# A change to a kernel

A Trainium2 kernel in raw Bass for eight cores. Each change is traced through the code before it is run; then its result is given, and at the end why.

## The inputs

From the reference program:

~~~python
kernel_name = 'mk_hybrid_d1_jaxref_1024_317c5b'
~~~

The reference program's inputs, by name, type and shape, before any split over the cores:

~~~text
L0_attn_a_x: float32 [8, 2048, 1024]
L0_attn_a_q_proj_weight: float32 [1024, 1024]
L0_attn_a_k_proj_weight: float32 [1024, 1024]
L0_attn_a_v_proj_weight: float32 [1024, 1024]
L0_attn_a_o_proj_weight: float32 [1024, 1024]
L0_attn_b_Wq: float32 [1024, 1024]
L0_attn_b_Wv: float32 [1024, 1024]
L0_attn_b_Wg: float32 [1024, 1024]
L0_attn_b_Wo: float32 [1024, 1024]
L0_attn_b_beta: float32 [16]
L0_attn_b_ln_gamma: float32 [1024]
L0_attn_b_ln_beta: float32 [1024]
L0_ffn_gw1: float32 [256, 1024]
L0_ffn_gb1: float32 [256]
L0_ffn_gw2: float32 [8, 256]
L0_ffn_gb2: float32 [8]
L0_ffn_qWm: float32 [1024, 1024]
L0_ffn_qU: float32 [8, 1024, 16]
L0_ffn_qS: float32 [8, 16]
L0_ffn_qV: float32 [8, 16, 1024]
L0_ffn_qb: float32 [1024]
L0_ffn_kWm: float32 [1024, 1024]
L0_ffn_kU: float32 [8, 1024, 16]
L0_ffn_kS: float32 [8, 16]
L0_ffn_kV: float32 [8, 16, 1024]
L0_ffn_kb: float32 [1024]
L0_ffn_vWm: float32 [1024, 1024]
L0_ffn_vU: float32 [8, 1024, 16]
L0_ffn_vS: float32 [8, 16]
L0_ffn_vV: float32 [8, 16, 1024]
L0_ffn_vb: float32 [1024]
L0_ffn_oWm: float32 [1024, 1024]
L0_ffn_oU: float32 [8, 1024, 16]
L0_ffn_oS: float32 [8, 16]
L0_ffn_oV: float32 [8, 16, 1024]
L0_ffn_ob: float32 [1024]
~~~

## The kernel

This version passes the check below. Parts that the changes do not touch are left out, as marked.

~~~python
import numpy as np
import ml_dtypes
import concourse.bass as bass
import concourse.mybir as mybir
from concourse.bass_utils import run_bass_kernel_spmd
F32 = mybir.dt.float32
BF16 = mybir.dt.bfloat16
AF = mybir.ActivationFunctionType
ALU = mybir.AluOpType
AX = mybir.AxisListType
D = 1024
T = 2048
ND = 8
NT = 16
NP = 8
DH = 64
CH = 512
EPS = 1e-5
ASCALE = float(DH) ** -0.5
NRING = 6
FFN = ("f1", "f2")
class Grp:
    def __init__(self, kind, L, args, n, w, by="v", source=None):
        self.kind, self.L, self.args = kind, L, args
        self.n, self.w, self.by, self.source = n, w, by, source
        self.done_k = None
        self.f = self.rel = self.bank = None
        self.before = None
class Cyc:
    def __init__(self, g, tk, last):
        self.g, self.tk, self.last = g, tk, last
        self.tiles = []
        self.pv = self.dn = None
class Att:
    def __init__(self, L, h, p, n):
        self.L, self.h, self.p = L, h, p
        self.n = n
        self.gi = None
class Plan:
    def __init__(self):
        self.steps = []
        self.at = {}
# ... lines 43 to 51 left out
        self.norms = []
    def step(self, *a):
        self.steps.append(a)
    def count(self, name, key=None, n=1):
        self.cnt[name] = self.cnt.get(name, 0) + n
        if key is not None:
            self.at[key] = self.cnt[name]
        return self.cnt[name]
    def delay(self, d, key, *a):
        self.later.append((self.tick + d, key, a))
    def flush(self, upto=None, key=None):
        keep = []
        for due, k, a in self.later:
            if (upto is not None and due <= upto) or (key is not None and k == key):
                self.special(a)
            else:
                keep.append((due, k, a))
        self.later = keep
    def special(self, a):
# ... lines 71 to 75 left out
        if a[0] == "ln2":
            L, t = a[1:]
            if L in ("a", "b"):
                self.count("pr", ("pr", L, t))
                self.step("pr", L, t)
            if t + 3 < NT:
                self.xl(L, t + 3)
    def advance(self):
        self.tick += 1
        self.flush(upto=self.tick)
    def begin(self, grp):
        bank = self.banks[self.turn % len(self.banks)]
        self.turn += 1
        grp.bank = bank
        grp.before = self.bank_user.get(bank)
        self.bank_user[bank] = grp
        self.nf += 1
        grp.f = self.nf
        self.at[("f", grp.kind, grp.L) + grp.args] = grp.f
    def atoms(self, grp, i0, i1):
        if i0 == 0:
            if grp.kind == "T":
                self.flush(key=("ln", grp.L, grp.args[0]))
            self.begin(grp)
        self.step("F", grp, i0, i1)
        if i1 == grp.n:
            if grp.by == "v":
                self.nv += 1
                grp.rel = self.nv
                self.at[("v", grp.kind, grp.L) + grp.args] = grp.rel
            else:
                self.na += 1
                grp.rel = self.na
                self.at[("a", grp.kind, grp.L) + grp.args] = grp.rel
            self.step("fe", grp)
            self.after(grp)
    def after(self, grp):
        L, k, a = grp.L, grp.kind, grp.args
        if k == "K":
            self.count("sq", ("sqk", L) + a)
# ... lines 116 to 122 left out
        elif k == "O" and a[1] == 1:
            t = a[0]
            self.step("xs", L, t)
            if L != "f2":
                self.norm(L, t)
            elif t + 3 < NT:
                self.xl(L, t + 3)
        elif k == "EV" and a[1] == 1:
# ... lines 131 to 134 left out
        elif k in ("EK", "EQ") and a[-1] == 1:
            self.raw_next(L, grp.rel)
    def raw_next(self, L, rel):
        if self.raws[L]:
            self.step("rl", L, self.raws[L].pop(0), "evicted", rel)
    def xl(self, L, t):
        if L in FFN:
            self.count("ob", ("ob", L, t))
        self.step("xl", L, t)
    def norm(self, L, t):
        self.count("ln1", ("ln1", L, t))
        self.step("ln1", L, t)
        self.delay(1, ("ln", L, t), "rs", L, t)
        self.delay(2, ("ln", L, t), "ln2", L, t)
    def dense(self, items):
        for it in items:
            if isinstance(it, Grp):
                self.atoms(it, 0, it.n)
                self.advance()
            else:
                self.do(it)
    def do(self, st):
        self.step(*st)
    def snap(self):
        return (self.nf, self.nv, self.na)
def build_plan():
    P = Plan()
    def o_items(L, tiles, by="v"):
        out = []
        for i, t in enumerate(tiles):
            if t == 0:
                out += [("xl", L, x) for x in range(3)]
            out.append(Grp("O", L, (t, 0), ND, 1.0))
            if L != "f2" and i > 1:
                out.append(Grp("T", L, (tiles[i - 2],), ND, 0.35, by))
            out.append(Grp("O", L, (t, 1), ND, 1.0))
        if L != "f2":
            out += [Grp("T", L, (x,), ND, 0.35, by) for x in tiles[-2:]]
        return out
    def f_pre(L):
        done = ("f", "Q", "a", 1, NP - 1, 1) if L == "f1" else ("f", "bg", "b", 3, 7)
        for key in ("Uv", "Uk", "Uq", ("V", 6), ("V", 7)):
            P.step("rl", L, key, "projected", done)
        P.step("vb", L, done)
    def kq_items(L, h, p, k_ch):
        out = []
        ek, eq = [], []
        if L in FFN:
            if k_ch and p + 1 < NP:
                ek = [Grp("EK", L, (p + 1, i), 4, 0.35) for i in range(2)]
# ... lines 185 to 193 left out
        nq = Grp("NQ", L, (h, p), 2, 1.0, source=qs[1])
        for g in nk + [nq]:
            P.at[("nid", g.kind, L) + g.args] = len(P.norms)
            P.norms.append(g)
        if len(ks) == 4:
            out += ks[:3] + [nk[0], ks[3]] + ek[:1] + [qs[0]] + ek[1:] + [nk[1], qs[1], nq] + eq
        elif len(ks) == 2:
            out += ks + [qs[0], nk[0], qs[1], nq]
        else:
            out += qs + [nq] + eq
        return out
    def do(st):
        if st[0] == "xl":
            P.xl(st[1], st[2])
        elif st[0] == "wl":
            P.count("wl" + st[2], st)
            P.step("wl", st)
        elif st[0] == "f_pre":
            f_pre(st[1])
        else:
            P.step(*st)
    P.do = do
    def needs(g):
        k, L, a = g.kind, g.L, g.args
        if k in ("K", "Q") and L in FFN:
            return [("E" + k, L) + ((a[0], 1) if k == "K" else (a[0], a[1], 1))]
        if k == "K" and a[1] >= 2 or k == "Q" and a[0] == 1:
            return [("T", "x", NT - 1)]
        if k == "EK":
            return [("K", L, a[0] - 1, 3)]
        if k == "EQ":
            return [("Q", L, 0, NP - 1, 1) if a[:2] == (1, 0) else ("Q", L, a[0], a[1] - 1, 1)]
        if k == "V":
            return [("T", "x", a[0])]
        if k == "T" and L != "x":
            return [("O", L, a[0] + 2, 0) if a[0] < 6 else ("O", L, 7, 1)]
        return []
    def attention(L, h, jobs):
        P.banks, P.turn = [7], 0
        P.step("att_on", P.nv, P.na)
        if h == 1:
            P.at[("base", L)] = P.nf
        causal = L == "a"
        cyc = []
        for p in range(NP):
            n = 8 * h + 8 if causal else NT
            g = Att(L, h, p, n)
            P.ng += 1
            g.gi = P.ng
            P.at[("att", L, h, p)] = g.gi
            for tk in range(n):
                c = Cyc(g, tk, tk == n - 1)
                for cl in range(2):
                    j = tk - 8 * h - 4 * cl
                    s = 128 * j if causal and j > 0 else 0
                    if s < CH:
                        P.nt += 1
                        c.tiles.append((cl, s, causal and j >= 0, P.nt))
                P.ncy += 1
                c.pv = P.ncy
                P.at[("cyc", P.nt)] = c
                for (_, _, _, ti) in c.tiles:
                    P.at[("tile", ti)] = c
                cyc.append(c)
        per = len(cyc) // NP
        queue, pre = [], []
        for items, by in jobs:
            for it in items:
                if isinstance(it, Grp):
                    late = 6 if it.kind in ("EK", "EQ") else 0
                    queue.append((it, min(by * per - 2 + late, len(cyc) - 1), (by - 1) * per, pre))
                    pre = []
                else:
                    pre.append(it)
        rest = pre
        wleft = [sum(it.w * it.n for it, b, _, _ in queue if b <= k) for k in range(len(cyc))]
        done_w = 0.0
        credit = 0.0
        cur, ai = None, 0
        def ready(e, k):
            it, early = e[0], e[2]
            if it.kind == "Q" and k < early:
                return False
            if it.source is not None:
                return it.source.done_k is not None and k >= it.source.done_k + 2
            return all(("f",) + key in P.at for key in needs(it))
        def run(e, k, a1):
            nonlocal cur, ai, done_w, credit
            it = e[0]
            if cur is None:
                for st in e[3]:
                    P.do(st)
                cur, ai = e, 0
            P.atoms(it, ai, a1)
            credit -= (a1 - ai) * it.w
            done_w += (a1 - ai) * it.w
            ai = a1
            if ai == it.n:
                it.done_k = k
                queue.remove(e)
                cur, ai = None, 0
        def first(k, small):
            for e in queue:
                if (e[0].n * e[0].w <= 3.0) == small:
                    if not ready(e, k):
                        return None
                    return e
            return None
        def fill(k, wide):
            e = cur
            if e is None and credit > (3.0 if wide else 6.0):
                e = first(k, False)
            if e is None and credit > 0:
                e = first(k, True)
            if e is not None:
                run(e, k, e[0].n)
        def overdue(k):
            while cur is not None or any(e[1] <= k for e in queue):
                e = cur or next(e for e in queue if e[1] <= k)
                run(e, k, e[0].n)
        pend = []
        def close(c):
            P.nd += 1
            for x in pend:
                x.dn = P.nd
            P.step("D", list(pend))
            pend.clear()
            if not c.last:
                return
            if h == 1 and L == "a" and c.g.p < 6:
                P.step("rl", "f1", ("V", c.g.p), "scored", c.pv)
            if h == 1 and L == "f1":
                P.step("bw", c.g.p, c.pv)
            P.flush(key="gn")
            P.step("ge", c.g, c)
            P.count("cx", ("cx", L, h, c.g.p))
            for i in range(10):
                P.delay(1 + i * min(c.g.n - 2, 10) // 10, "gn", "gn", c.g, i)
        def values(k):
            P.step("PV", cyc[k])
            pend.append(cyc[k])
        for k, c in enumerate(cyc):
            P.step("S", c)
            P.step("E", c)
            if any(m for _, _, m, _ in c.tiles):
                for (_, _, m, ti) in c.tiles:
                    if m:
                        P.count("mk", ("mk", ti))
                P.step("mk", c)
            rate = 0.0
            for k2 in range(k, len(cyc)):
                need = wleft[k2] - done_w
                if need > 0:
                    rate = max(rate, need / (k2 - k + 1))
            credit = min(credit, 10.0) + rate
            if k % 2:
                fill(k, True)
            elif k > 0:
                wide = rate > 4.5
                values(k - 2)
                if wide:
                    fill(k, True)
                values(k - 1)
                if not wide:
                    fill(k, False)
                close(cyc[k - 1])
                if wide:
                    fill(k, True)
            if any(e[1] <= k for e in queue):
                overdue(k)
            P.advance()
        values(len(cyc) - 2)
        values(len(cyc) - 1)
        close(cyc[-1])
        P.flush(key="gn")
        overdue(len(cyc))
        for st in rest:
            P.do(st)
    def second_half(L, k_ch):
        out = o_items(L, list(range(8)))
        at_ = [i for i, g in enumerate(out) if isinstance(g, Grp) and g.kind == "O" and g.args[1] == 0]
        jobs = [(kq_items(L, 1, 1, k_ch), 1)]
        if L == "a":
            out.insert(at_[NP - 2], ("f_pre", "f1"))
        for p in range(2, NP):
            jobs.append((out[at_[p - 2] if p > 2 else 0:at_[p - 1]] + kq_items(L, 1, p, k_ch), p))
        jobs.append((out[at_[NP - 2]:], NP))
        attention(L, 1, jobs)
    P.banks, P.turn = [7, 0, 1, 2, 3], 0
    do(("wl", "a", "K", 0, 0))
    do(("wl", "a", "Q", 0, 0))
    for t in range(3):
        P.xl("x", t)
    def do_x(st):
        if st[0] == "norm":
            P.norm("x", st[1])
        else:
            do(st)
    P.do = do_x
    kq = {(g.kind,) + g.args: g for g in kq_items("a", 0, 0, (0, 1)) if isinstance(g, Grp)}
    items = [("norm", 0), ("norm", 1)]
    for t in range(8):
# ... lines 396 to 404 left out
    P.flush(upto=P.tick + 5)
    late = {}
    for t in range(8, NT):
        x = [Grp("T", "x", (8,), ND, 0.35)] if t == 8 else []
        if t < NT - 2:
            x += [("norm", t + 2)]
        if t + 1 < NT:
            x.append(Grp("T", "x", (t + 1,), ND, 0.35))
        late[t] = x + [Grp("V", "a", (t, 0), ND, 1.0), Grp("V", "a", (t, 1), ND, 1.0)]
    jobs = []
    for p in range(2, NP):
        with_p = [8, 9] if p == 2 else [p + 7]
        x = kq_items("a", 0, p, (0, 1))
        for t in with_p:
            x = x[:4] + late[t] + x[4:] if t == with_p[-1] else late[t] + x
        jobs.append((x, p))
    jobs.append((late[NT - 1] + kq_items("a", 1, 0, (2, 3)), NP))
    attention("a", 0, jobs)
    P.flush(upto=P.tick + 5)
    do(("wl", "a", "O", 0, 0))
    second_half("a", (2, 3))
    P.flush(upto=P.tick + 5)
    def o_dense(L, tiles):
        its = o_items(L, tiles, "a")
        for g in its[:4]:
            P.atoms(g, 0, ND - 1)
        for g in its[:4]:
            P.atoms(g, ND - 1, ND)
            P.advance()
        P.dense(its[4:])
        P.flush(upto=P.tick + 5)
    def tail(L):
        P.banks, P.turn = [7, 0, 1, 2, 3], 0
        P.step("att_off", P.nt, P.nv)
        o_dense(L, list(range(8, NT)))
    def ffn(L):
        seq = [x for p in range(NP) for x in (("K", 0, p), ("Q", 0, p))] + [("Q", 1, 0), ("Q", 1, 1)]
        for p in range(1, NP):
            if p + 1 < NP:
                seq.append(("Q", 1, p + 1))
        P.raws[L] = seq
        if L == "f2":
            f_pre(L)
        P.step("f_load", L, P.ncy, P.nd)
# ... lines 449 to 465 left out
        items += [Grp("EQ", L, (0, 0, i), 4, 0.35) for i in range(2)]
        for m in range(NT):
            items += [Grp("V", L, (m, j), ND, 1.0) for j in range(2)]
        eo = [[Grp("EO", L, (blk, j), 1, 1.0) for j in range(2)] for blk in range(ND)]
        for it in kq_items(L, 0, 0, (0, 1, 2, 3)):
            items.append(it)
            if it.kind in ("K", "Q") and eo:
                items += eo.pop(0)
        for x in eo:
            items += x
        P.dense(items)
        P.flush(upto=P.tick + 5)
        jobs = []
        for p in range(1, NP):
            jobs.append((kq_items(L, 0, p, (0, 1, 2, 3)), p))
        jobs.append((kq_items(L, 1, 0, ()), NP))
        attention(L, 0, jobs)
        P.flush(upto=P.tick + 5)
        second_half(L, ())
        P.flush(upto=P.tick + 5)
    def b_layer():
# ... lines 487 to 489 left out
        P.banks, P.turn = [7, 0, 1, 2, 3, 4, 5, 6], 0
        def bap(c, d):
            P.count("ba", ("ba", c, d))
            P.step("bap", c, d)
        for c in range(4):
            o = {}
            if c >= 1:
                its = o_items("b", list(range(4 * c - 4, 4 * c)))
                n_o = [i for i, g in enumerate(its) if isinstance(g, Grp) and g.kind == "O" and g.args[1] == 0]
                o = {3: its[:n_o[1]], 4: its[n_o[1]:n_o[2]], 6: its[n_o[2]:n_o[3]], 7: its[n_o[3]:]}
            for d in range(ND):
# ... lines 501 to 506 left out
            if c == 3:
                for blk in range(6):
                    P.step("rl", "f2", ("V", blk), "projected", ("f", "bq", "b", 3, 7))
            P.dense([Grp("bs", "b", (c, 0), ND, 1.0), Grp("bs", "b", (c, 1), ND, 1.0)])
            P.step("bst", c)
# ... lines 512 to 521 left out
    def b_tail():
        o_dense("b", list(range(12, NT)))
# ... lines 524 to 528 left out
def _mk_consts():
    identb = np.eye(128, dtype=np.float32).astype(ml_dtypes.bfloat16)
    ones = np.ones((128, 128), dtype=ml_dtypes.bfloat16)
    p = np.arange(128)[:, None]
    f = np.arange(128)[None, :]
    tri = (f >= p).astype(np.float32)
    tri2 = np.concatenate([tri, tri], axis=1).astype(ml_dtypes.bfloat16)
    selp = np.zeros((128, 8), dtype=np.float32)
    for q in range(128):
        selp[q, q // 16] = 1.0
    return dict(IDENTB=identb, ONES=ones, TRI=tri2, SELP=selp)
ARENA = {"x": ("XB", None), "a": ("XA", "XB"), "f1": ("XB", "XA"),
         "b": ("XA", "XB"), "f2": ("XB", "XA")}
NEXT = {"x": "a", "a": "f1", "f1": "b", "b": "f2"}
SRC = {"x": "xin", "a": "xin", "f1": "Xs", "b": "Xs", "f2": "Xs"}
DST = {"a": "Xs", "f1": "Xs", "b": "Xs", "f2": "y"}
class Eng:
    def __init__(self, eng):
        self.e = eng
        self.seen = {}
    def wait_ge(self, sem, v):
        if v and v > self.seen.get(sem.name, 0):
            self.seen[sem.name] = v
            self.e.wait_ge(sem, v)
def build_program():
    nc = bass.Bass("TRN2", target_bir_lowering=False)
    P = build_plan()
    at = P.at
    dr = {}
    def din(name, shape, dtype=F32):
        dr[name] = nc.dram_tensor(name, shape, dtype, kind="ExternalInput")
# ... lines 560 to 583 left out
    dr["y"] = nc.dram_tensor("y", [T, D], F32, kind="ExternalOutput")
    dr["Xs"] = nc.dram_tensor("Xs", [T, D], F32, kind="Internal")
    def sb(name, shape, dt):
        return nc.alloc_sbuf_tensor(name, shape, dt)
    XA = sb("XA", [128, 16384], BF16)
    XB = sb("XB", [128, 16384], BF16)
    KT = sb("KT", [128, 16384], BF16)
    VT = sb("VT", [128, 16384], BF16)
    W1 = sb("W1", [128, 8192], BF16)
    ARE = {"XA": XA, "XB": XB}
    IDENTB = sb("IDENTBs", [128, 128], BF16)
    ONES = sb("ONESs", [128, 128], BF16)
    TRI = sb("TRIs", [128, 256], BF16)
    SELP = sb("SELPs", [128, 8], F32)
    CST = sb("CST", [128, 64], F32)
    FBQ, FBK = CST[:, 0:8], CST[:, 8:16]
    GB1, GB2 = CST[:, 16:18], CST[:, 18:26]
    FS = CST[:, 26:30]
    BETA, GAM, BET = CST[:, 30:38], CST[:, 38:46], CST[:, 46:54]
    EPSC = CST[:, 54:55]
    GW2 = sb("GW2s", [128, 16], F32)
    LAM = sb("LAM", [128, 8], F32)
    CAR = sb("CAR", [128, 8], F32)
    SM = sb("SM", [128, 96], F32)
    PWR = sb("PWR", [128, 2], F32)
    NEGC = sb("NEGC", [128, 16], F32)
    KMX = sb("KMX", [128, 32], F32)
    ONESF = sb("ONESF", [128, 1], F32)
    STT = [sb(f"STT{i}", [128, 12], F32) for i in range(2)]
    MV = [sb(f"MV{i}", [128, 2], F32) for i in range(2)]
    RSD = [sb(f"RSD{i}", [128, 2], F32) for i in range(2)]
    MISC = sb("MISC", [128, 29 * 1024], BF16)
    mo = [0]
    def misc(n):
        a = MISC[:, mo[0]:mo[0] + n]
        mo[0] += n
        return a
    RING = [misc(1024) for _ in range(NRING)]
    QT = [misc(1024) for _ in range(2)]
    KS = misc(1024)
    QS = misc(1024)
    RAWB = [misc(2048) for _ in range(2)]
    RAW = [a.bitcast(F32) for a in RAWB]
    LVT = {x: misc(1024) for x in "kqv"}
    LU = {x: misc(1024) for x in "kqv"}
    LVT["o"], LU["o"] = LVT["v"], LU["v"]
    SQ = misc(2048)
    DN = misc(1024).bitcast(F32)
    PVF = [misc(1024).bitcast(F32) for _ in range(2)]
    RB = [misc(1024).bitcast(F32) for _ in range(2)]
    OB = misc(2048).bitcast(F32)
# ... lines 635 to 637 left out
    ACC = {"a": MISC[:, 17408:19456].bitcast(F32), "b": MISC[:, 20480:22528].bitcast(F32)}
    YB = [[MISC[:, i * 4096 + d * 512:i * 4096 + (d + 1) * 512] for d in range(ND)]
          for i in range(2)]
    YQ = [MISC[:, 8192 + d * 512:8192 + (d + 1) * 512] for d in range(ND)]
    ST = [MISC[:, 12288 + i * 1024:12288 + (i + 1) * 1024].bitcast(F32) for i in range(2)]
    BM = [MISC[:, 14336 + i * 1024:14336 + (i + 1) * 1024].bitcast(F32) for i in range(4)]
    Z1 = [MISC[:, 18432 + i * 1024:18432 + (i + 1) * 1024].bitcast(F32) for i in range(2)] + PVF
    GT = [[VT[:, 8192 + i * 4096 + d * 512:8192 + i * 4096 + (d + 1) * 512]
           for d in range(ND)] for i in range(2)]
    BW = {"bv": KT[:, 0:8192], "bq": KT[:, 8192:16384], "bg": VT[:, 0:8192]}
    PSD = [nc.alloc_psum_tensor(f"psd{i}", [128, 1024], F32) for i in range(2)]
    PSX = [nc.alloc_psum_tensor(f"psx{i}", [128, 512], F32) for i in range(4)]
    BK = [PSD[0][:, 0:512], PSD[0][:, 512:1024], PSD[1][:, 0:512], PSD[1][:, 512:1024],
          PSX[0][:], PSX[1][:], PSX[2][:], PSX[3][:]]
    PVB = [BK[4], BK[5]]
    DENB = BK[6]
    def xcol(name, dt, t0, n):
        o = (t0 // 1024) * 8192 + dt * 1024 + t0 % 1024
        return ARE[name][:, o:o + n]
    def xt(L, dt, t0, n):
        return xcol(ARENA[L][0], dt, t0, n)
    def ctx(L, dt, t0, n):
        return xcol(ARENA[L][1], dt, t0, n)
    def scratch(L, t):
        if L == "x":
            return XB, 8192
        if L == "b" and t < 8:
            return XB, 8192
        return ARE[ARENA[L][0]], 0
    def xo(L, t):
        a, base = scratch(L, t)
        base += (t % 3) * 2048
        return a[:, base:base + 2048].bitcast(F32)
    def xn(L, t):
        a, base = scratch(L, t)
        base += 6144 + (t % 2) * 1024
        return a[:, base:base + 1024]
# ... lines 675 to 678 left out
    vFE, vGE, vCX, vLN, vXN, vPR, vGT, vBS, vBA, vSF = (
        sem("v_grp"), sem("v_pvout"), sem("v_ctx"), sem("v_stat"), sem("v_xn"), sem("v_pool"),
        sem("v_gate"), sem("v_bst"), sem("v_bap"), sem("v_self"))
# ... lines 682 to 686 left out
           "Q": [sem("d_wq0"), sem("d_wq1")]}
# ... lines 688 to 699 left out
    NCO = 16 * len(consts)
    dv = {}
    n = {"xl": [0] * 3, "xs": [0] * 3}
    for st in P.steps:
# ... lines 704 to 719 left out
    for st in P.steps:
# ... lines 721 to 731 left out
    def rawplace(L, s_):
        if s_ < 2:
            return RAW[s_]
        if s_ < 5:
            o = 8192 + (s_ - 2) * 2048
            return ARE[ARENA[L][1]][:, o:o + 2048].bitcast(F32)
        return KT[:, (s_ - 5) * 2048:(s_ - 4) * 2048].bitcast(F32)
    def raw(key):
        return rawplace(key[0], rawslot[key])
    def vbias(L):
        return ARE[ARENA[L][1]][:, 8192 + 3 * 2048:16384].bitcast(F32)
    NGV, NGA = 16, 3
    def gate_v(L, n_):
        return (at[("gate", L)] - 1) * NGV + n_
    with nc.Block("main") as blk:
        @blk.tensor
        def _(t_):
# ... lines 749 to 751 left out
            def operands(g):
                L, a, k = g.L, g.args, g.kind
                if g.before is not None:
                    if g.before.by == "v":
                        t.wait_ge(vFE, g.before.rel)
                    else:
                        t.wait_ge(aGE, g.before.rel)
                if k in ("V", "K", "Q", "bv", "bq", "bg"):
                    prev = {"a": "x", "f1": "a", "b": "f1", "f2": "b"}[L]
                    hi = {"V": lambda: a[0], "K": lambda: 4 * a[1] + 3,
                          "Q": lambda: 8 * a[0] + 4 * a[2] + 3}.get(k, lambda: 4 * a[0] + 3)()
# ... lines 763 to 774 left out
                elif k in ("K", "Q"):
                    if L in FFN:
                        e = "E" + k
                        key = ("v", e, L, a[0], 1) if k == "K" else ("v", e, L, a[0], a[1], 1)
# ... lines 779 to 811 left out
            def atom(g, i):
                L, a, k, o = g.L, g.args, g.kind, BK[g.bank]
                st, sp = i == 0, i == g.n - 1
                if k == "V":
# ... lines 816 to 818 left out
                if k == "K":
                    p, ch = a
                    w = KS if L in FFN else KS2[(at[("wl", L, "K", ch // 2, p)] - 1) % 2]
                    return mm(o, w[:, i * 128:(i + 1) * 128], xt(L, i, ch * CH, CH), start=st, stop=sp)
                if k == "Q":
                    h, p, cl = a
                    w = QS if L in FFN else QS2[(at[("wl", L, "Q", h, p)] - 1) % 2]
                    return mm(o, w[:, i * 128:(i + 1) * 128],
                              xt(L, i, h * 1024 + cl * CH, CH), start=st, stop=sp)
                if k in ("NK", "NQ"):
                    b = (at[("nid", k, L) + a] % 2) * 1024 + i * CH
                    return mm(o, ONES[:], SQ[:, b:b + CH], start=st, stop=sp)
                if k == "EV" or k == "EO":
                    b, j = a
                    x = "v" if k == "EV" else "o"
                    return mm(o, LVT[x][:, b * 128:(b + 1) * 128], LU[x][:, j * 512:(j + 1) * 512],
                              start=st, stop=sp)
                if k == "EK" or k == "EQ":
                    x = "k" if k == "EK" else "q"
                    p = a[0] if k == "EK" else a[1]
                    b = 4 * a[-1] + i
                    return mm(o[:, i * 128:(i + 1) * 128], LVT[x][:, b * 128:(b + 1) * 128],
                              LU[x][:, p * 128:(p + 1) * 128], start=True, stop=True)
                if k == "O":
                    tt, j = a
# ... lines 844 to 857 left out
            for st in P.steps:
                if st[0] == "F":
# ... lines 860 to 862 left out
                    for i in range(st[2], st[3]):
                        if g.kind in ("bv", "bq", "bg") and g.args[0] == 0 and i == 0:
                            if g.kind == "bg":
                                t.wait_ge(dBG, 16 * ND)
                            else:
                                t.wait_ge(dBW[g.args[1]], 32)
                        if g.kind == "O" and g.L == "b":
                            t.wait_ge(vBA, at[("ba", g.args[0] // 4, i)])
                        elif g.kind == "O" and i == ND - 1:
                            t.wait_ge(vCX, at[("cx", g.L, g.args[0] // 8, NP - 1)])
                        ins = atom(g, i)
                    if st[3] == g.n:
                        ins.then_inc(sFL, 1)
                elif st[0] == "att_on":
                    t.wait_ge(vFE, st[1])
                    t.wait_ge(aGE, st[2])
                elif st[0] == "att_off":
                    t.wait_ge(aEX, st[1])
                    t.wait_ge(vFE, st[2])
                elif st[0] == "b_begin":
                    t.wait_ge(vCX, at[("cx", "f1", 1, NP - 1)])
                elif st[0] == "S":
                    c = st[1]
                    g = c.g
                    L, h, p = g.L, g.h, g.p
                    t.wait_ge(vFE, at[("v", "Q", L, h, p, 1)])
                    t.wait_ge(vFE, at[("v", "K", L, p, c.tk // 4)])
                    ks = KT[:, p * 2048 + c.tk * 128:p * 2048 + (c.tk + 1) * 128]
                    q = QT[g.gi % 2]
                    for (cl, s, _, ti) in c.tiles:
                        if ti > 2:
                            t.wait_ge(aEX, ti - 2)
                        pd = PSD[(ti - 1) % 2]
                        mm(pd[:, s:CH], ks[0:64, :], q[0:64, cl * CH + s:(cl + 1) * CH],
                           start=True, stop=True, tile_position=(0, 0))
                        mm(pd[:, CH + s:2 * CH], ks[64:128, :], q[64:128, cl * CH + s:(cl + 1) * CH],
                           start=True, stop=True, tile_position=(64, 0)).then_inc(sSC, 1)
                elif st[0] == "PV":
                    c = st[1]
                    g = c.g
                    if c.tk == 0:
                        t.wait_ge(vGE, g.gi - 1)
                        t.wait_ge(vFE, max(at[("v", "V", g.L, m, j)]
                                           for m in range(g.n) for j in range(2)))
                    va = VT[:, c.tk * 1024 + g.p * 128:c.tk * 1024 + (g.p + 1) * 128]
                    for (cl, s, msk, ti) in c.tiles:
                        t.wait_ge(aEX, ti)
                        if msk:
                            t.wait_ge(gMK, at[("mk", ti)])
                        r = RING[(ti - 1) % NRING]
                        lastk = c.tk == g.n - 1 - (4 if (g.L == "a" and cl == 0) else 0)
                        mm(PVB[cl][0:64, s:CH], va[:, 0:64], r[:, s:CH],
                           start=(c.tk == 0), stop=lastk, tile_position=(0, 0))
                        ins = mm(PVB[cl][64:128, s:CH], va[:, 64:128], r[:, CH + s:2 * CH],
                                 start=(c.tk == 0), stop=lastk, tile_position=(0, 64))
                    ins.then_inc(sPV, 1)
                elif st[0] == "D":
                    for c in st[1]:
                        g = c.g
                        for (cl, s, _, ti) in c.tiles:
                            r = RING[(ti - 1) % NRING]
                            lastk = c.tk == g.n - 1 - (4 if (g.L == "a" and cl == 0) else 0)
                            for hd in range(2):
                                q0 = 64 * cl + 32 * hd
                                ins = mm(DENB[q0:q0 + 32, s:CH], ONES[:, 0:32],
                                         r[:, hd * CH + s:(hd + 1) * CH],
                                         start=(c.tk == 0), stop=lastk, tile_position=(0, q0))
                    ins.then_inc(sDN, 1)
                elif st[0] == "gate":
                    L = st[1]
                    src = "a" if L == "f1" else "b"
                    t.wait_ge(dGL, 32 * at[("gl", L)])
                    t.wait_ge(vFE, st[2])
                    t.wait_ge(aGE, st[3])
                    t.wait_ge(vGE, st[4])
                    t.wait_ge(vSF, 2)
                    t.wait_ge(gPR, at[("pr", src, NT - 1)])
                    for dt in range(ND):
                        ins = mm(BK[4][:, 16 + dt:17 + dt], ACC[src][:, dt * 128:(dt + 1) * 128], ONESF[:],
                                 start=True, stop=True)
                    ins.then_inc(sGA, 1)
                    t.wait_ge(vGT, gates[0] * NGV + 1)
                    for i in range(2):
                        for dt in range(ND):
                            ins = mm(BK[4][:, i:i + 1], GW1[:, dt * 256 + i * 128:dt * 256 + (i + 1) * 128],
                                     SM[:, dt:dt + 1], start=(dt == 0), stop=(dt == ND - 1))
                    ins.then_inc(sGA, 1)
                    t.wait_ge(aGT, gates[0] * NGA + 2)
                    for i in range(2):
                        ins = mm(BK[5][:, 0:8], SM[:, 8 + i:9 + i].broadcast_to([128, 128]),
                                 GW2[:, i * 8:(i + 1) * 8], start=(i == 0), stop=(i == 1))
                    ins.then_inc(sGA, 1)
                    gates[0] += 1
        @blk.scalar
        def _(s_):
            s = Eng(s_)
            gates = [0]
            nself = [0]
            s_.dma_start(IDENTB[:], dr["IDENTB"][:]).then_inc(dID, 16)
# ... lines 962 to 964 left out
            for st in P.steps:
                if st[0] == "E":
# ... lines 967 to 969 left out
                    sc = ASCALE if g.L == "a" else 1.0
                    col = (g.gi - 1) % 16
                    for (cl, q0, _, ti) in c.tiles:
                        s.wait_ge(sSC, ti)
                        if ti > NRING:
                            o = at[("tile", ti - NRING)]
                            s.wait_ge(sPV, o.pv)
                            s.wait_ge(sDN, o.dn)
                        pd = PSD[(ti - 1) % 2][:].rearrange("p (a n) -> p a n", a=2)[:, :, q0:CH]
                        r = RING[(ti - 1) % NRING].rearrange("p (a n) -> p a n", a=2)[:, :, q0:CH]
                        s_.activation(r, pd, AF.Exp, bias=NEGC[:, col:col + 1],
                                      scale=sc).then_inc(aEX, 1)
                elif st[0] == "fe" and st[1].by == "a":
                    g = st[1]
                    L, a = g.L, g.args
                    s.wait_ge(sFL, g.f)
                    if g.kind == "T":
                        nx = NEXT[L]
                        src = BK[g.bank].bitcast(BF16).rearrange("p (a n) -> p a n", a=ND)
# ... lines 989 to 991 left out
                        s_.copy(dst, src).then_inc(aGE, 1)
                    elif g.kind == "bg":
                        c, d = a
                        if c >= 2:
# ... lines 996 to 1020 left out
                elif st[0] == "gate":
                    L = st[1]
# ... lines 1023 to 1030 left out
        def _(v_):
# ... lines 1032 to 1036 left out
            def chain(ins):
                nself[0] += 1
                ins.then_inc(vSF, 1)
            def join():
                v.wait_ge(vSF, nself[0])
            chain(v_.memset(EPSC, EPS))
            chain(v_.memset(ONESF[:], 1.0))
            for st in P.steps:
                if st[0] == "att_on":
                    v.wait_ge(dCO, NCO)
                if st[0] == "fe" and st[1].by == "v":
                    g = st[1]
                    L, a, k, o = g.L, g.args, g.kind, BK[g.bank]
                    v.wait_ge(sFL, g.f)
                    if k == "V":
                        m, j = a
                        dst = VT[:, m * 1024 + j * 512:m * 1024 + (j + 1) * 512]
                        if L in FFN:
                            v.wait_ge(dGL, 32 * at[("gl", L)])
                            ins = v_.tensor_add(dst, o, vbias(L)[:, j * 512:(j + 1) * 512])
                        else:
                            ins = v_.tensor_copy(dst, o)
                    elif k == "K":
                        p, ch = a
                        dst = KT[:, p * 2048 + ch * CH:p * 2048 + (ch + 1) * CH]
                        if L in FFN:
                            ins = v_.tensor_scalar(dst, o, FBK[:, p:p + 1], None, ALU.add)
                        else:
                            ins = v_.tensor_copy(dst, o)
                    elif k == "Q":
                        h, p, cl = a
                        dst = QT[at[("att", L, h, p)] % 2][:, cl * CH:(cl + 1) * CH]
                        if L in FFN:
                            ins = v_.tensor_scalar(dst, o, FBQ[:, p:p + 1], ASCALE, ALU.add, ALU.mult)
                        else:
                            ins = v_.tensor_copy(dst, o)
                    elif k == "NK":
# ... lines 1074 to 1076 left out
                        else:
                            chain(v_.reduce_max(KMX[:, 13:14], o, AX.X))
                            join()
                            ins = v_.tensor_tensor(KMX[:, p:p + 1], KMX[:, p:p + 1], KMX[:, 13:14],
                                                   ALU.max)
                    elif k == "NQ":
                        h, p = a
# ... lines 1084 to 1099 left out
                    elif k == "O":
                        tt, j = a
                        if L in FFN:
                            v.wait_ge(gOB, at[("ob", L, tt)])
                        v.wait_ge(dXL[tt % 3], dv[("xl", L, tt)])
# ... lines 1105 to 1116 left out
                            init = 0.0
                        else:
                            v.wait_ge(vSF, car_at[d])
                            init = CAR[:, d:d + 1]
                        ins = v_.tensor_tensor_scan(ST[d % 2], LAM[:, d:d + 1].broadcast_to([128, CH]),
                                                    o, init, ALU.mult, ALU.add)
                    elif k == "bq":
                        c, d = a
                        v.wait_ge(vFE, at[("v", "bv", "b", c, d)])
                        if c >= 2:
                            v.wait_ge(sFL, at[("f", "bs", "b", c - 2, 0)])
                        chain(v_.tensor_copy(CAR[:, d:d + 1], ST[d % 2][:, CH - 1:CH]))
                        car_at[d] = nself[0]
                        ins = v_.tensor_tensor(YB[c % 2][d], o, ST[d % 2], ALU.mult)
                    elif k == "bs":
                        c, w = a
                        dst = BM[0] if w == 0 else BM[1]
                        ins = v_.tensor_scalar(dst, o, 1.0 / D, None, ALU.mult)
                    ins.then_inc(vFE, 1)
                elif st[0] == "ge":
                    g, c = st[1], st[2]
                    v.wait_ge(vCX, at[("cx", g.L, g.h, g.p)] - 1)
                    v.wait_ge(sPV, c.pv)
                    v.wait_ge(sDN, c.dn)
                    v_.tensor_copy(PVF[0], PVB[0])
                    v_.tensor_copy(PVF[1], PVB[1])
                    v_.tensor_copy(DN, DENB).then_inc(vGE, 1)
                elif st[0] == "gn":
                    g, i = st[1], st[2]
                    if i < 4:
                        v.wait_ge(vGE, g.gi)
                        d = DN[:, i * 128:(i + 1) * 128]
                        chain(v_.reciprocal(d, d))
                        gn_at[i] = nself[0]
                    elif i < 8:
                        v.wait_ge(vSF, gn_at[3])
                        cl = (i - 4) // 2
                        for q in range(2 * (i % 2), 2 * (i % 2) + 2):
                            q0 = 64 * cl + 32 * (q // 2)
                            ins = v_.tensor_copy(RB[cl][32 * q:32 * q + 32, :], DN[q0:q0 + 32, :])
                        chain(ins)
                        gn_at[i] = nself[0]
                    else:
                        cl = i - 8
                        v.wait_ge(vSF, gn_at[5 + 2 * cl])
                        if g.L in FFN and g.h == 0 and g.p == 0:
                            for tt in (13, 14, 15):
                                v.wait_ge(dXS[tt % 3], dv[("xs", "a" if g.L == "f1" else "b", tt)])
                        ins = v_.tensor_mul(ctx(g.L, g.p, g.h * 1024 + cl * CH, CH), PVF[cl], RB[cl])
                        if cl == 1:
                            ins.then_inc(vCX, 1)
                elif st[0] == "ln1":
                    _, L, tt = st
                    if L == "x":
                        v.wait_ge(dXL[tt % 3], dv[("xl", L, tt)])
# ... lines 1172 to 1219 left out
                elif st[0] == "gate":
                    L = st[1]
                    base = gates[0] * NGV
                    nv_ = [base]
                    def gi_(ins):
                        nv_[0] += 1
                        ins.then_inc(vGT, 1)
                    def gj():
                        v.wait_ge(vGT, nv_[0])
# ... lines 1229 to 1232 left out
                    gj()
                    gi_(v_.max(SM[:, 24:32], SM[:, 16:24]))
                    gj()
                    gi_(v_.tensor_scalar(SM[:, 31:32], SM[:, 24:25], -1.0, None, ALU.mult))
# ... lines 1237 to 1256 left out
                elif st[0] == "o_load" and st[1] in FFN:
                    L = st[1]
# ... lines 1259 to 1263 left out
        def _(g_):
# ... lines 1265 to 1269 left out
            for st in P.steps:
# ... lines 1271 to 1313 left out
                if st[0] == "wl":
# ... lines 1315 to 1322 left out
                    elif x == "O":
                        g.wait_ge(sFL, at[("f", "V", "a", NT - 1, 1)])
                        g_.dma_start(W1[:].rearrange("q (i j) -> q i j", i=ND),
                                     dr["aWo"][:].rearrange("(i q) j -> q i j", q=128)
# ... lines 1327 to 1338 left out
                elif st[0] == "sq":
# ... lines 1340 to 1350 left out
                    if nid >= 2:
                        g.wait_ge(sFL, P.norms[nid - 2].f)
                    o = (nid % 2) * 1024 + i * CH
                    g_.tensor_mul(SQ[:, o:o + CH], src, src).then_inc(gSQ, 1)
                elif st[0] == "mk":
                    g.wait_ge(dCO, NCO)
                    for (cl, s0, m, ti) in st[1].tiles:
                        if m:
                            g.wait_ge(aEX, ti)
                            r = RING[(ti - 1) % NRING].rearrange("p (a n) -> p a n", a=2)[:, :, s0:s0 + 128]
                            g_.tensor_mul(r, r, TRI[:].rearrange("p (a n) -> p a n", a=2)
# ... lines 1362 to 1367 left out
                elif st[0] == "f_load":
                    L = st[1]
# ... lines 1370 to 1373 left out
                elif st[0] == "o_load" and st[1] in FFN:
                    L = st[1]
                    g.wait_ge(sFL, at[("f", "EV", L, ND - 1, 1)])
                    g_.dma_start(LVT["o"], dr["fVTo"][:]).then_inc(dOL, 16)
                elif st[0] == "o_load":
                    g.wait_ge(sFL, at[("f", "O", "f1", NT - 1, 1)])
                    g_.dma_start(W1[:].rearrange("q (i j) -> q i j", i=ND),
                                 dr["bWo"][:].rearrange("(i q) j -> q i j", q=128)
# ... lines 1382 to 1396 left out
        def _(p_):
            p = Eng(p_)
            for st in P.steps:
# ... lines 1400 to 1423 left out
                elif st[0] == "f_load":
                    L = st[1]
# ... lines 1426 to 1459 left out
def host_inputs(inp):
    c = np.ascontiguousarray
    def a(name):
        return np.asarray(inp[name], dtype=np.float32)
    def slices(w):
        return c(w.reshape(8, 128, 8, 128).transpose(0, 3, 2, 1).reshape(8, 128, 1024))
# ... lines 1466 to 1483 left out
    d["fbv"] = c(np.tile(a("L0_ffn_vb").reshape(1, D), (128, 1)))
    d["fbo"] = c(np.tile(a("L0_ffn_ob").reshape(1, D), (128, 1)))
# ... lines 1486 to 1488 left out
    d["gb2"] = c(np.tile(a("L0_ffn_gb2").reshape(1, 8), (128, 1)))
# ... lines 1490 to 1493 left out
def kernel(**inp):
    shared = host_inputs(inp)
    x = np.asarray(inp["L0_attn_a_x"])
    nc = build_program()
    in_maps = []
    for b in range(8):
        m = dict(shared)
        m["xin"] = np.ascontiguousarray(x[b])
        in_maps.append(m)
    res = run_bass_kernel_spmd(nc, in_maps, core_ids=list(range(8)))
    out = np.stack([np.asarray(r["y"]) for r in res.results], axis=0)
    return np.ascontiguousarray(out.astype(np.float32))
~~~

## The check

Each version is built for the chip and then run in the instruction-level simulator with its race detector on. The run must end, and the outputs must be finite and agree with the reference within bounds. A version can fail by a data race, a semaphore race, a deadlock, NaN or inf, wrong values, a read of memory that it has not written, or a refusal by the build. The simulator fills memory that was never written with NaN and refuses most reads of bytes that still belong to an earlier tile. The race detector takes semaphore waits and drains, with what follows from them, as order. Queue order serves between TensorE's matmuls and transposes, except in the row-tile case below; on another engine it does not order a compute instruction's write after an earlier compute instruction's read, whatever the distance. It also counts as data races, when nothing orders them, two engines on one PSUM bank and 32-partition quadrant, reads included; two matmuls from different row tiles of one tiling mode into one bank and quadrant; and two Pool instructions in which different Q7 cores both read or both write the same 16 partitions, the cores being counted from each operand's start partition. A wait on an engine's compute instruction covers its earlier compute instructions. Most reads of SBUF or PSUM bytes last written under another tensor's name are refused, padding included.

## Change 1, to the kernel above

~~~diff
--- before.py
+++ after.py
@@ -299,14 +299,22 @@
                         return None
                     return e
             return None
-        def fill(k, wide):
+        def fill(k, rate):
+            nonlocal credit
             e = cur
-            if e is None and credit > (3.0 if wide else 6.0):
+            if e is None and credit > 1.5:
                 e = first(k, False)
             if e is None and credit > 0:
                 e = first(k, True)
-            if e is not None:
-                run(e, k, e[0].n)
+            if e is None and credit > 0:
+                e = first(k, False)
+            if e is None:
+                return
+            it = e[0]
+            i = ai if cur is not None else 0
+            left = it.n - i
+            want = max(1, round(credit / it.w))
+            run(e, k, it.n if rate > 4.5 or left <= want + 1 else i + max(2, want))
         def overdue(k):
             while cur is not None or any(e[1] <= k for e in queue):
                 e = cur or next(e for e in queue if e[1] <= k)
@@ -329,41 +337,33 @@
             P.count("cx", ("cx", L, h, c.g.p))
             for i in range(10):
                 P.delay(1 + i * min(c.g.n - 2, 10) // 10, "gn", "gn", c.g, i)
-        def values(k):
-            P.step("PV", cyc[k])
-            pend.append(cyc[k])
         for k, c in enumerate(cyc):
-            P.step("S", c)
             P.step("E", c)
+            rate = 0.0
+            for k2 in range(k, len(cyc)):
+                need = wleft[k2] - done_w
+                if need > 0:
+                    rate = max(rate, need / (k2 - k + 1))
+            credit = min(credit, 6.0) + rate
+            P.step("S", c, 0)
+            fill(k, rate)
+            if any(e[1] <= k for e in queue):
+                overdue(k)
+            if len(c.tiles) == 2:
+                P.step("S", c, 1)
             if any(m for _, _, m, _ in c.tiles):
                 for (_, _, m, ti) in c.tiles:
                     if m:
                         P.count("mk", ("mk", ti))
                 P.step("mk", c)
-            rate = 0.0
-            for k2 in range(k, len(cyc)):
-                need = wleft[k2] - done_w
-                if need > 0:
-                    rate = max(rate, need / (k2 - k + 1))
-            credit = min(credit, 10.0) + rate
-            if k % 2:
-                fill(k, True)
-            elif k > 0:
-                wide = rate > 4.5
-                values(k - 2)
-                if wide:
-                    fill(k, True)
-                values(k - 1)
-                if not wide:
-                    fill(k, False)
-                close(cyc[k - 1])
-                if wide:
-                    fill(k, True)
-            if any(e[1] <= k for e in queue):
-                overdue(k)
+            if k > 0:
+                P.step("PV", cyc[k - 1])
+                pend.append(cyc[k - 1])
+                if len(pend) == 2:
+                    close(cyc[k - 1])
             P.advance()
-        values(len(cyc) - 2)
-        values(len(cyc) - 1)
+        P.step("PV", cyc[-1])
+        pend.append(cyc[-1])
         close(cyc[-1])
         P.flush(key="gn")
         overdue(len(cyc))
@@ -889,7 +889,7 @@
                     t.wait_ge(vFE, at[("v", "K", L, p, c.tk // 4)])
                     ks = KT[:, p * 2048 + c.tk * 128:p * 2048 + (c.tk + 1) * 128]
                     q = QT[g.gi % 2]
-                    for (cl, s, _, ti) in c.tiles:
+                    for (cl, s, _, ti) in c.tiles[st[2]:st[2] + 1]:
                         if ti > 2:
                             t.wait_ge(aEX, ti - 2)
                         pd = PSD[(ti - 1) % 2]
@@ -901,11 +901,12 @@
                     c = st[1]
                     g = c.g
                     if c.tk == 0:
-                        t.wait_ge(vGE, g.gi - 1)
                         t.wait_ge(vFE, max(at[("v", "V", g.L, m, j)]
                                            for m in range(g.n) for j in range(2)))
                     va = VT[:, c.tk * 1024 + g.p * 128:c.tk * 1024 + (g.p + 1) * 128]
                     for (cl, s, msk, ti) in c.tiles:
+                        if c.tk == 0 and g.gi > 1:
+                            t.wait_ge(vGE, 3 * (g.gi - 1) - 2 + cl)
                         t.wait_ge(aEX, ti)
                         if msk:
                             t.wait_ge(gMK, at[("mk", ti)])
@@ -917,6 +918,8 @@
                                  start=(c.tk == 0), stop=lastk, tile_position=(0, 64))
                     ins.then_inc(sPV, 1)
                 elif st[0] == "D":
+                    if st[1][0].tk == 0 and st[1][0].g.gi > 1:
+                        t.wait_ge(vGE, 3 * (st[1][0].g.gi - 1))
                     for c in st[1]:
                         g = c.g
                         for (cl, s, _, ti) in c.tiles:
@@ -934,7 +937,7 @@
                     t.wait_ge(dGL, 32 * at[("gl", L)])
                     t.wait_ge(vFE, st[2])
                     t.wait_ge(aGE, st[3])
-                    t.wait_ge(vGE, st[4])
+                    t.wait_ge(vGE, 3 * st[4])
                     t.wait_ge(vSF, 2)
                     t.wait_ge(gPR, at[("pr", src, NT - 1)])
                     for dt in range(ND):
@@ -1138,13 +1141,13 @@
                     v.wait_ge(vCX, at[("cx", g.L, g.h, g.p)] - 1)
                     v.wait_ge(sPV, c.pv)
                     v.wait_ge(sDN, c.dn)
-                    v_.tensor_copy(PVF[0], PVB[0])
-                    v_.tensor_copy(PVF[1], PVB[1])
+                    v_.tensor_copy(PVF[0], PVB[0]).then_inc(vGE, 1)
+                    v_.tensor_copy(PVF[1], PVB[1]).then_inc(vGE, 1)
                     v_.tensor_copy(DN, DENB).then_inc(vGE, 1)
                 elif st[0] == "gn":
                     g, i = st[1], st[2]
                     if i < 4:
-                        v.wait_ge(vGE, g.gi)
+                        v.wait_ge(vGE, 3 * g.gi)
                         d = DN[:, i * 128:(i + 1) * 128]
                         chain(v_.reciprocal(d, d))
                         gn_at[i] = nself[0]
~~~

### Trace

1. Hunks in order.
   - `fill(k, rate)`: large-item threshold becomes 1.5, groups may run in pieces. Touches bank 7 and the F/fe step order.
   - Attention loop: `E` before `S`; `S` split in two with `fill`/`overdue` between; `PV` once per cycle for k-1; `D` every second cycle; credit cap 6.0.
   - PE `S`: takes `c.tiles[st[2]:st[2] + 1]`; PSD banks 0 to 3.
   - PE `PV`: vGE wait per `cl`, banks 4 and 5. PE `D`: new vGE wait, bank 6.
   - `gate`: `3 * st[4]`. `ge`: three vGE increments. `gn`: `3 * g.gi`.

2. vGE arithmetic. Each `ge` now adds 3: PVF[0] copy, PVF[1] copy, DN copy. For gi=2 the first `PV` waits 1 for cl 0 and 2 for cl 1, and the first `D` waits 3. For gi=3 they are 4, 5, 6. For the last group, gi=48 (three attention layers of 16), they are 139, 140, 141. Value 3(gi-1)-2 means that the copy out of bank 4 has completed. Group 1 skips the waits, having no predecessor. All increments come from VectorE, whose queue the Trainium skill describes as strict FIFO, so one value names one set of completed copies.

3. Bank conflicts at the handover. Could PE write bank 5 while VectorE still copies it? The cl 1 matmuls wait for the second increment. While PE writes bank 4 after value 1, VectorE reads bank 5 or 6. `D` writes DENB (bank 6) only after value 3. At tk=0 the causal case gives j=-8h-4cl, never positive, so s=0 and both tiles exist. Both banks therefore get their wait, and later matmuls sit behind on PE.

4. Could the new `D` wait land on the wrong pair? `pend` reaches two at k=2 with cycles (0,1), at k=4 with (2,3), and at k=16 with (14,15). Group lengths are 8 or 16, all even, so no pair spans groups and `st[1][0].tk == 0` identifies each group's first pair. Every last cycle has an odd index, hence is the one passed to `close`. After the loop `pend` holds cyc[-2]; cyc[-1] is added and closed. No PV or D is missing or doubled.

5. Does the last `ge` of a group precede the next PV on PE without a cycle? With n=16, cyc[15] gets PV and D at k=16, and `ge` is emitted there. PV(16) comes at k=17. `ge` waits sPV and sDN of work already ahead on PE, plus vCX from earlier `gn` steps flushed before it. PVF is overwritten only after vCX, whose increment on the cl 1 multiply covers the cl 0 multiply. The chain closes.

6. `gn` step 0 waits `3 * g.gi`, all three copies, before the reciprocal on DN. Later reads of PVF follow that wait in the same stream. The `gate` factor matches if st[4] is `P.ng`; the emitting line is left out, and it held the old one-per-group unit that was passed unscaled.

7. The ring. NRING=6, two tiles per cycle: E(k) reuses tiles of cycle k-3. PV(k-3) is in iteration k-2. D(k-3) is in iteration k-1 when k-3 is even, or k-2 when odd. PE's S(k) comes after both, needing aEX ti-2, i.e. E(k-1). E(k-1) needs D(k-4), earlier still. For k=3: tile 7 needs tile 1, cycle 0, whose D is at k=2. With one tile per cycle the distance grows. No cycle.

8. Split S. Tiles keep their ti order (0, then 1), so sSC counts are unchanged. `E` placed first in the plan matters only to ScalarE's stream; attention groups default to `by="v"`, so no ScalarE evacuation is moved across it. A single-tile cycle has only index 0, and the second `S` is guarded by `len(c.tiles) == 2`. `mk` is emitted after both. PV(k-1) waits aEX and gMK of a previous cycle.

9. Partial groups. An O group at credit 3.4 runs 3 atoms, then continues. `cur` bars any other group from bank 7 until it ends. S, PV and D touch banks 0 to 6 only, so has_written bits of bank 7 are not cleared midway. EK/EQ write four separate columns, each complete. The operand waits per group are partly left out, but `o_dense` already splits groups at ND-1. Negative credit gives want=1 and a step of 2, or the end; progress is assured.

10. Does `needs` fail because `("f", ...)` is set at `begin`, before a piecewise group ends? Another group starts only with `cur` None, hence after the last atom. KS is thus rewritten after K(p,3), through sFL.

11. QT reuse: the Q evacuation shows no own wait. Q(p) is barred until k=(p-1)*per, where the S steps of group p-2 are all on PE earlier; its sFL wait covers them. At that very k, S(c,0) and S(c,1) belong to group p-1 and read the other QT.

12. Larges now start above credit 1.5; could norms starve and block Pool? `sq` waits `P.norms[nid - 2].f`, and `mk` follows on Pool, while PV waits gMK. In layer a, h=0, sq of K(p+1,0) waits for NK(p). A cycle needs K(p+1,0) complete in iteration k and NK(p) issued after PV(k). Job weight is about 55 over 8 cycles, 6.9 each, of which 48 is large. After the previous deadline at 8(p-1)-2, credit allows the next large past 48 only when the cumulative pace exceeds about 49.5, which is the eighth cycle, k=8p-2. `overdue` in that iteration issues NK(p) before PV(k-1). One cycle earlier is still safe, since PV(8p-3) follows that overdue. Lines of `kq_items` and the `sq` emission are left out, so this margin is estimated.

13. In h=1 the pace is about 3.4 of 16 cycles and O groups stand in front of K(p+1), so the margin is no smaller. In FFN layers no `mk` exists, and EK stands in order behind the first NK.

14. Deadlines by*per-2 still put Q, K and NQ of group p before its S and E, although `overdue` now follows S(c,0): the final forced iteration is two cycles early.

15. Weighing. No unordered access was found. The riskiest new access is the early PV into bank 4, closed by `t.wait_ge(vGE, 3 * (g.gi - 1) - 2 + cl)`. The residual risk is a Pool/PE deadlock from norm starvation in step 12, which pacing and `overdue` appear to prevent. The forecast is a pass.

Verdict before the run: it passes the check (chance of passing: 71 in 100).

### Result

The version deadlocked.

~~~text
DeadlockException: Deadlock detected!
simulate(): machine quiescent with 5 timeline(s) still parked — deadlock:
  Core 0: PE waits for PL, PL waits for PE.
  Core 0: PE is stuck at I-626 (EventSemaphore, just before kernel.py:915): g_mask (Sem119) is 11 and must be >= 12. PL I-24162 (TensorTensor, kernel.py:1364) would add 1, but comes 3 instructions after I-24159, where PL is stuck; 116 more instructions would add to it.
  Core 0: PL is stuck at I-24159 (EventSemaphore, just before kernel.py:1357): t_grp (Sem103) is 49 and must be >= 50. PE I-645 (Matmult, kernel.py:830) would add 1, but comes 19 instructions after I-626, where PE is stuck; 790 more instructions would add to it.
  Core 0: ACT is stuck at I-16249 (EventSemaphore, just before kernel.py:983): t_score (Sem100) is 21 and must be >= 22. PE I-641 (Matmult, kernel.py:898) would add 1, but comes 15 instructions after I-626, where PE is stuck; 1322 more instructions would add to it.
  Core 0: DVE is stuck at I-20460 (EventSemaphore, just before kernel.py:1079): t_grp (Sem103) is 49 and must be >= 50. PE I-645 (Matmult, kernel.py:830) would add 1, but comes 19 instructions after I-626, where PE is stuck; 790 more instructions would add to it.
  Core 0: SP is stuck at I-25661 (EventSemaphore, just before kernel.py:1420): v_xn (Sem113) is 12 and must be >= 13. DVE I-20510 (TensorScalarPtr, kernel.py:1191) would add 1, but comes 50 instructions after I-20460, where DVE is stuck; 51 more instructions would add to it.
~~~

## Trying a fix

Step 12 names this cycle but wrongly dismisses it. PE's PV of cycle 11 needs `g_mask` 12. On Pool that mask follows the square of K(3,0), which waits for `t_grp` 50, the group NK(2). Recounted at a rate of about 6.4, `fill` issues T10 at k=10, K(3,0) at k=11 as group 48, K(3,1) at k=12 and NK(2) only at k=13, after that PV. `credit > 1.5` set it off: a ready small group is passed over while the first large one is ready. The repair can keep a ready small group ahead of later large ones. Doing so in `fill` covers all halves, and also keeps T(t-2) ahead of O(t,1), whose `ln2` likely reuses that `xn` slot. A guard on K alone would not.

~~~diff
--- before.py
+++ after.py
@@ -305,4 +305,7 @@
             if e is None and credit > 1.5:
                 e = first(k, False)
+                s = first(k, True)
+                if e is not None and s is not None and queue.index(s) < queue.index(e):
+                    e = s
             if e is None and credit > 0:
                 e = first(k, True)
~~~

NK(2) becomes ready two cycles after K(2,1), while Q(2,0) and Q(2,1) still precede K(3,0), so it now reaches PE before that square is queued on Pool. The same order holds for T and O groups. With one group per `fill`, small groups use whole cycles, so `overdue` may run more, between the two S steps. The pacing seems to leave those a cycle apart. Chance of passing: 77 in 100.

The patched version passed the check.

The run confirms that the fault is gone, although the patched version was not run on a chip. The patch cures it by queue position: the first small group in the queue, if it is ready, goes before a first large one that stands later. `fill` looks only at the first group of each size. The price is the free overtaking of such groups by large ones above credit 1.5, EK and T included. `needs` still states no norm dependency, and that is another place to mend. The `xn` reuse rests on left-out lines, and no run tested the T and O order alone. The recount takes K and Q as eight atoms of weight 1.0 each. Their lines in `kq_items`, and those that give a square its norm id, are left out too.

## Why change 1 failed

The rule is the code's own waits on in-order streams: a square must not stand on Pool ahead of a mask that PE needs before it reaches the norm that the square waits for, two ids back. `needs` never stated this; before the change the thresholds 3.0 and 6.0 and the other pacing kept the order. The Trainium skill's page on hangs names unsatisfiable semaphore waits as a cause, so a chip would hang too (not run).

The trace in hindsight. Step 12 asked whether norms could starve and block Pool, named the right waits, then estimated the margin away: "the eighth cycle, k=8p-2", which is 14 for p=2. It assumed 55 units over 8 cycles with 48 large, which is a later job. Job 2 takes tiles 8 and 9 (`with_p = [8, 9] if p == 2`), starts at k=0 and is due at cycle 14, with about 76 units.

It also assumed that work follows the job's own deadline. `rate = max(rate, need / (k2 - k + 1))` takes the steepest later deadline, likely about 402/63 or 6.4 per cycle, against 76/15 or 5.1. After twelve cycles that is about 77 units, past the 72.4 of job 2's larges and its transposes, so the next job's first large already starts.

Step 15 relied on `overdue`, which acts for job 2 only at k=14. Step 9's three-atom O group belongs to h=1, where the pace is below 4.5, and that step holds; in layer a's h=0, at about 6.4, `fill` runs each group whole. Step 7's ring check holds, but covers only the ring.

To carry over. When a change retunes a scheduler that lets large groups overtake small ones, check for each engine wait on a small group that `needs` or the queue order enforces it. If only pacing does, run the credit by hand for each job from the first on, using the rate set by later deadlines.
